# A change to a kernel

A Trainium2 kernel in raw Bass. Each change is traced through the code before it is run; then its result is given, and at the end why.

## The inputs

From the reference program:

~~~python
kernel_name = 'mk_adaln_d2_jaxref_r8_f7e1dc'
~~~

The reference program's inputs, by name, type and shape:

~~~text
L0_attn_hidden_states: float32 [2, 1024, 256]
L0_attn_in_proj_w: float32 [1024, 256]
L0_attn_conv_w: float32 [512, 4]
L0_attn_conv_b: float32 [512]
L0_attn_x_proj_w: float32 [48, 512]
L0_attn_dt_proj_w: float32 [512, 16]
L0_attn_dt_proj_b: float32 [512]
L0_attn_A_log: float32 [512, 16]
L0_attn_D: float32 [512]
L0_attn_out_proj_w: float32 [256, 512]
L0_ffn_router_w: float32 [8, 256]
L0_ffn_gate_w: float32 [8, 688, 256]
L0_ffn_up_w: float32 [8, 688, 256]
L0_ffn_down_w: float32 [8, 256, 688]
L0_c: float32 [2, 256]
L0_wmod: float32 [256, 1536]
L1_attn_Wq: float32 [3, 256, 256]
L1_attn_Wk: float32 [3, 256, 256]
L1_attn_Wv: float32 [3, 256, 256]
L1_attn_fc_w: float32 [256, 256]
L1_attn_fc_b: float32 [256]
L1_ffn_norm1_w: float32 [256]
L1_ffn_norm2_w: float32 [256]
L1_ffn_wq: float32 [256, 2048]
L1_ffn_wk: float32 [256, 512]
L1_ffn_wv: float32 [256, 512]
L1_ffn_wo: float32 [2048, 256]
L1_ffn_gate_w: float32 [256, 8]
L1_ffn_w1: float32 [8, 256, 512]
L1_ffn_w3: float32 [8, 256, 512]
L1_ffn_w2: float32 [8, 512, 256]
L1_c: float32 [2, 256]
L1_wmod: float32 [256, 1536]
~~~

## The kernel

This version passes the check below. Parts that the changes do not touch are left out, as marked.

~~~python
from contextlib import ExitStack, contextmanager
import numpy as np
import concourse.bass as bass
from concourse import mybir
P = 128
F32 = mybir.dt.float32
BF16 = mybir.dt.bfloat16
F32R = mybir.dt.float32r
I32 = mybir.dt.int32
U32 = mybir.dt.uint32
ALU = mybir.AluOpType
ACT = mybir.ActivationFunctionType
AX_X = mybir.AxisListType.X
B, L, D = 2, 1024, 256
NT = B * L // P
TB = L // P
KC = D // P
EPS = 1e-5
DI, NS, DTR, DC = 512, 16, 16, 4
CD = DI // P
EXP = 8
SLOT_TILES = 2 * NT + EXP - 1
# ... lines 23 to 26 left out
class Own:
    def __init__(self, eng, sem):
        self.eng, self.sem, self.base, self.n = eng, sem, 0, 0
    def mark(self, ins):
        ins.then_inc(self.sem, 1)
        self.n += 1
# ... lines 33 to 49 left out
def flat(ap):
    return ap.rearrange("p a b -> p (a b)")
# ... lines 52 to 84 left out
def modulation(nc, g, layer, c_in, wmod, first=None):
    ctx = ExitStack()
    with ctx:
        sb = lambda n, s, d=F32: ctx.enter_context(nc.sbuf_tensor(f"m{layer}_{n}", s, d))
        sem = lambda n: ctx.enter_context(nc.semaphore(f"m{layer}_{n}"))
        cT, sc, w = sb("cT", [P, KC, B]), sb("sc", [P, KC, B]), sb("w", [P, KC, 6 * D])
        sign, size = sb("sign", [P, B, 2, D]), sb("size", [P, B, 2, D])
        s_in, s_silu, s_mm, s_raw = g.mod_sems
        s_own = sem("own")
# ... lines 94 to 97 left out
        def _(sp):
            with nc.allow_non_contiguous_dma(reason="256 values"):
                for b in range(B):
                    for k in range(KC):
                        sp.dma_start(cT[:, k, b:b + 1], c_in[b, k * P:(k + 1) * P].rearrange("(p a) -> p a", a=1)).then_inc(s_in, 16)
            sp.dma_start(w[:, :, :], wmod.rearrange("(k p) n -> p k n", p=P)).then_inc(s_in, 16)
# ... lines 104 to 112 left out
        def _(act):
            act.wait_ge(s_in, (layer + 1) * LOADED)
            act.activation(sc[:, :, :], cT[:, :, :], ACT.Silu).then_inc(s_silu, 1)
            act_sqrt(act, g.nrm, g, 1)
            for b in range(B):
                act.wait_ge(s_mm, layer * B + b + 1)
                act.activation(mod[:, b, :], ps[:, 4 * b:4 * b + 3, :].rearrange("p a n -> p (a n)"),
                               ACT.Copy).then_inc(s_raw, 1)
        @block.tensor
        def _(pe):
            pe.wait_ge(s_silu, layer + 1)
# ... lines 124 to 130 left out
        def _(dve):
# ... lines 132 to 135 left out
            dve.wait_ge(s_raw, (layer + 1) * B)
# ... lines 137 to 147 left out
def mamba(nc, g, w_in, conv_w, conv_b, xproj, dtw, dtb, a_log, dskip, w_out):
    ctx = ExitStack()
    with ctx:
        sb = lambda n, s, d=F32: ctx.enter_context(nc.sbuf_tensor(f"mb_{n}", s, d))
        sem = lambda n: ctx.enter_context(nc.semaphore(f"mb_{n}"))
# ... lines 153 to 164 left out
        xn = bb[:, 0:2, :].rearrange("p a (t d) -> p (a t) d", d=D)
# ... lines 166 to 172 left out
        parts = sb("parts", [96, L], BF16)
        dbx, h = sb("dbx", [P, 2, L]), sb("h", [P, 2, L])
        s_in = sem("in")
        s_own = sem("own")
        s_sel = sem("sel")
        s_pad = sem("pad")
        s_am = sem("am")
        s_xn = sem("xn")
# ... lines 181 to 184 left out
        s_xd, s_parts = sem("xd"), sem("parts")
# ... lines 186 to 192 left out
        s_op, s_res = sem("op"), sem("res")
# ... lines 194 to 197 left out
        def _(sp):
# ... lines 199 to 204 left out
            for dst, src in loads:
                sp.dma_start(dst, src).then_inc(s_in, 16)
            sp.wait_ge(s_in, 16 * len(loads))
        LOADED = 160
        @block.vector
        def _(dve):
# ... lines 211 to 213 left out
            dve.memset(xp[:, :, 0:DC - 1], 0.0).then_inc(s_pad, 1)
            with dve.Fori(0, B) as b, own.turn(b, B, TB + 1 + CD * 2 + 4 + CD + CD * (NS + 1) + TB):
# ... lines 216 to 222 left out
                dve.tensor_tensor(xn, xn, over(modvec(mod, b, SA), TB), ALU.add).then_inc(s_xn, 1)
                for k in range(CD):
                    dve.wait_ge(s_tap, b * CD + k + 1)
                    for tap in range(DC - 1):
                        ins = dve.scalar_tensor_tensor(xc[:, k, :], xp[:, k, tap:tap + L], cw[:, k, tap:tap + 1],
# ... lines 228 to 239 left out
                dve.tensor_tensor(parts[64:96, :], rest, mid[:, :], ALU.subtract).then_inc(s_parts, 1)
# ... lines 241 to 247 left out
                with dve.Fori(0, CD) as k, own.turn(k, CD, NS + 1):
# ... lines 249 to 265 left out
                    dve.tensor_tensor(xk, xk, flat(z[:, ds(k), :]), ALU.mult).then_inc(s_gated, 1)
                for j in range(TB):
                    dve.wait_ge(s_op, b * TB + j + 1)
                    if j:
                        dve.wait_ge(s_res, 1 + b * TB + j)
                    xj = flat(x[:, ds(b * TB + j), :])
                    own(dve.tensor_tensor(h[:, 0, 0:D], ps[:, j, 0:D], modvec(mod, b, GA), ALU.mult))
                    dve.tensor_tensor(xj, xj, h[:, 0, 0:D], ALU.add).then_inc(s_res, 1)
                dve.wait_ge(s_res, 1 + b * TB + TB)
        @block.scalar
        def _(act):
            act.wait_ge(s_in, LOADED)
            act.activation(sel[:, :], sel_f[:, :], ACT.Copy).then_inc(s_sel, 1)
            act.activation(am[:, :, :], am[:, :, :], ACT.Exp).then_inc(s_am, 1)
            act.wait_ge(s_am, 1)
            act.activation(am[:, :, :], am[:, :, :], ACT.Copy, scale=-1.0).then_inc(s_am, 1)
            act.wait_ge(s_am, 2)
            act.wait_ge(s_pad, 1)
            with act.Fori(0, B) as b:
                for q in range(4):
                    act.wait_ge(s_tr, b * 4 + q + 1)
                    act.activation(hT[:, q // 2, (q % 2) * 512:(q % 2) * 512 + 512], ps[:, q, :], ACT.Copy).then_inc(s_hT, 1)
                for e in range(16):
                    act.wait_ge(s_ip, b * 16 + e + 1)
                    c, t = e // 2, e % 2
                    if c < CD:
                        act.activation(xp[:, c, DC - 1 + t * 512:DC - 1 + (t + 1) * 512], ps[:, e % 8, :],
                                       ACT.Copy).then_inc(s_xp, 1)
                    else:
                        act.activation(z[:, c - CD, t * 512:(t + 1) * 512], ps[:, e % 8, :], ACT.Silu).then_inc(s_z, 1)
                    if c < CD and t:
                        act.wait_ge(s_xp, b * 8 + e + 1)
                        act.activation(xc[:, c, :], xp[:, c, DC - 1:], ACT.Identity, bias=cb[:, c:c + 1],
                                       scale=cw[:, c, DC - 1:DC]).then_inc(s_tap, 1)
                for k in range(CD):
                    act.wait_ge(s_conv, b * CD + k + 1)
                    act.activation(xa[:, k, :], xc[:, k, :], ACT.Silu).then_inc(s_xa, 1)
# ... lines 303 to 306 left out
                for k in range(CD):
                    act.wait_ge(s_abs, b * CD + k + 1)
                    act.activation(abs_v[:, k, :], abs_v[:, k, :], ACT.Exp, scale=-1.0).then_inc(s_exp, 1)
# ... lines 310 to 313 left out
                for n in range(0, NS, 2):
                    act.wait_ge(s_bps, b * NS + n + 1)
                    act.activation(bb[:, n, :], pair(n % 4), ACT.Copy).then_inc(s_bb[0], 1)
                for half in s_bb:
                    act.wait_ge(half, (b + 1) * HALF)
                with act.Fori(0, CD) as k:
                    act.wait_ge(s_gated, 1 + b * CD + k)
                    for n in range(NS):
# ... lines 322 to 324 left out
                        act.activation(pair(2 + n % 2), flat(xp[:, ds(k), DC - 1:]), ACT.Exp,
                                       scale=flat(am[:, ds(k), n:n + 1])).then_inc(s_da, 1)
# ... lines 327 to 338 left out
        def _(pe):
            pe.wait_ge(s_in, LOADED)
            pe.wait_ge(s_sel, 1)
            with pe.Fori(0, B) as b:
                pe.wait_ge(s_xn, b + 1)
                pe.wait_ge(s_res, 1 + b * TB)
# ... lines 345 to 381 left out
                with pe.Fori(0, CD) as k:
                    for half in s_bb:
                        pe.wait_ge(half, (b + 1) * HALF)
                    def c_row(n, t, at):
                        pe.wait_ge(s_g, 1 + 2 * at + (t + 1 if n else 0))
                        pe.matmul(ps[:, t, :], sel[:, NS + n:NS + n + 1].to_broadcast([96, P]),
                                  parts[:, t * 512:(t + 1) * 512], start=True, stop=True).then_inc(s_c, 1)
# ... lines 389 to 421 left out
        names = "abc"[:len(shape)]
        return v.rearrange("p (" + " ".join(names) + ") -> p " + " ".join(names), **dict(zip(names[:-1], shape[:-1])))
def spread(ap, n):
    p, d = ap.shape
    return ap.rearrange("p (d a) -> p d a", a=1).to_broadcast([p, d, n])
# ... lines 427 to 434 stand in the diff
        sb = lambda n, s, d=F32: ctx.enter_context(nc.sbuf_tensor(f"e{layer}_{n}", s, d))
        sem = lambda n: g.moe_sems[n]
        x, mod, ps, ident = g.x, g.mod, g.ps, g.ident
        FB = 1 if F <= 512 else 2
        FN = F // FB
# ... lines 440 to 443 left out
        S = SLOT_TILES
        W = D + EXP
        RING = 4
        NG = NT // 4
        ROWS = B * L
        wg, wu = sb("wg", [P, EXP, KC, F]), sb("wu", [P, EXP, KC, F])
        wd = sb("wd", [P, EXP, NF, D])
        xn = sb("xn", [P, NT, W])
        nrm = norm_buffers(sb, f"e{layer}_n")
# ... lines 453 to 459 stand in the diff
        c = Carve(work[:, :])
        xTg = c([2, KC, 4 * P])
        c = Carve(work[:, :])
        xT, hT = c([2, KC * P]), c([2, NF * P])
        hid = sb("hid", [P, 2 * F + 2 * D])
        c = Carve(hid[:, :])
        sg, hh, yo = c([F]), c([F]), c([2, D])
        c = Carve(hid[:, :])
        lg, tk, hot, incl = c([EXP, NT]), c([EXP, NT]), c([2, EXP, NT]), c([EXP, NT])
        posr, slot, hs2, cmp = c([EXP, NT]), c([EXP, NT]), c([2, EXP, NT]), c([EXP, NT])
        wsum = c([2, EXP, NT])
        c = Carve(hid[:, :])
        cmpt, idv, id1, pad = c([S, EXP - 1]), c([2, S]), c([S]), c([S])
# ... lines 473 to 479 stand in the diff
        top, ex, den, prob = sb("top", [P, 2, NT]), sb("ex", [P, NT]), sb("den", [P, NT]), sb("prob", [P, 2, NT])
        slotf, tilef, inf = sb("slotf", [P, 2 * NT]), sb("tilef", [P, 2 * NT]), sb("inf", [P, 2 * NT])
# ... lines 482 to 487 stand in the diff
        warm = sb("warm", [P, 1])
        modT = sb("modT", [P, 4 * KC]) if hs is None else None
# ... lines 490 to 497 stand in the diff
        s_tr, s_xT, s_lg, s_lgT, s_bt = sem("tr"), sem("xT"), sem("lg"), sem("lgT"), sem("bt")
# ... lines 499 to 505 stand in the diff
        NIN = 2 + (norm_w is not None)
        WPER = 16 * (3 + (FULL < NF))
        @block.sync
        def _(sp):
            sp.dma_start(cst[:, :], g.d["moec"]).then_inc(s_in, 16)
# ... lines 511 to 518 stand in the diff
                sp.dma_start(wd[:, e, 0:FULL, :], down_w[e, 0:FULL * P].rearrange("(c p) d -> p c d", p=P)).then_inc(s_w[e], 16)
                if FULL < NF:
                    sp.dma_start(wd[0:F - FULL * P, e, FULL, :], down_w[e, FULL * P:F]).then_inc(s_w[e], 16)
            weights(0)
            weights(1)
            if hs is None:
                sp.wait_ge(s_xn, 1)
            else:
                sp.wait_ge(s_nrm, NG)
            sp.dma_start(rows[0:ROWS, 0:D].rearrange("(j p) d -> p j d", p=P), xn[:, :, 0:D]).then_inc(s_rows, 16)
            sp.wait_ge(s_wt, 1)
            with nc.allow_non_contiguous_dma(reason="8 weights of a token"):
                sp.dma_start(rows[0:ROWS, D:W].rearrange("(j p) d -> p j d", p=P), xn[:, :, D:W]).then_inc(s_rows, 16)
# ... lines 532 to 546 stand in the diff
                for b in range(B):
                    v = slice(b * TB, (b + 1) * TB)
                    pool.tensor_tensor(res[:, v, :], hs[:, v, :], over(mod[:, b, GB * D:(GB + 1) * D], TB),
                                       ALU.mult).then_inc(s_pad, 1)
                    pool.wait_ge(s_pad, b + 1)
                    ins = pool.tensor_tensor(x[:, v, :], x[:, v, :], res[:, v, :], ALU.add)
                ins.then_inc(s_res, 1)
            pool.wait_ge(s_rows, 16 * 3)
            pool.wait_ge(s_ids, 1)
            def gather(i):
                pool.indirect_dma_start(xin[:, i % RING, :], None, rows[:, :],
# ... lines 558 to 574 stand in the diff
            for r in range(NG):
                act.wait_ge(s_tr, r + 1)
                if r >= 2:
                    act.wait_ge(s_lg, r - 1)
                if hs is None:
                    act.wait_ge(s_modT, 1)
                for k in range(KC):
                    if hs is None:
                        q = (r // (NG // B)) * 2 * KC + k
                        ins = act.activation(xTg[:, r % 2, k, :], ps[:, 2 * (r % 2) + k, :], ACT.Identity,
                                             bias=modT[:, q + KC:q + KC + 1], scale=modT[:, q:q + 1])
                    else:
                        ins = act.activation(xTg[:, r % 2, k, :], ps[:, 2 * (r % 2) + k, :], ACT.Copy)
                ins.then_inc(s_xT, 1)
                if r >= 1:
                    act.wait_ge(s_lg, r)
                    if r >= 3:
                        act.wait_ge(s_bt, r - 2)
                    act.activation(lgT[:, (r - 1) % 2, :], ps[0:EXP, 4 + (r - 1) % 2, :], ACT.Copy).then_inc(s_lgT, 1)
            act.wait_ge(s_lg, NG)
            act.wait_ge(s_bt, NG - 2)
            act.activation(lgT[:, (NG - 1) % 2, :], ps[0:EXP, 4 + (NG - 1) % 2, :], ACT.Copy).then_inc(s_lgT, 1)
# ... lines 597 to 605 stand in the diff
                    act.wait_ge(s_h, i)
                act.activation(sg.rearrange("p (a n) -> p a n", a=FB), ps[:, 0:FB, 0:FN], ACT.Silu).then_inc(s_sg, 1)
                act.wait_ge(s_thp, i + 1)
                if i >= 2:
                    act.wait_ge(s_y, i - 1)
                for a in range(2):
                    n = HALF if a == 0 else NF - HALF
                    ins = act.activation(hT[:, i % 2, a * HALF * P:(a * HALF + n) * P], ps[:, 4 + a, 0:n * P], ACT.Copy)
                ins.then_inc(s_hts, 1)
        @block.tensor
        def _(pe):
            if hs is None:
                for b in range(B):
# ... lines 619 to 624 left out
            pe.wait_ge(s_in, 16 * NIN)
            def turn(r):
# ... lines 627 to 629 left out
                for k in range(KC):
                    for t in range(4):
                        tr = pe.transpose(ps[:, 2 * (r % 2) + k, t * P:(t + 1) * P],
                                          xn[:, 4 * r + t, k * P:(k + 1) * P], ident[:, :])
                tr.then_inc(s_tr, 1)
            def logits(r):
# ... lines 636 to 638 left out
                for k in range(KC):
                    mm = pe.matmul(ps[0:EXP, 4 + r % 2, :], rw[:, k, :], xTg[:, r % 2, k, :], start=(k == 0), stop=(k == KC - 1))
                mm.then_inc(s_lg, 1)
            def back(r):
                pe.wait_ge(s_lgT, r + 1)
                if r == 0 and hs is None:
                    pe.wait_ge(s_modT, 1)
                for t in range(4):
                    tr = pe.transpose(ps[:, 6, (4 * r + t) * EXP:(4 * r + t + 1) * EXP], lgT[:, r % 2, t * P:(t + 1) * P],
                                      ident[0:EXP, 0:EXP])
# ... lines 649 to 662 left out
            pe.wait_ge(s_v0, 1)
# ... lines 664 to 676 left out
            def gate_up(i, e):
# ... lines 678 to 688 left out
                mm.then_inc(s_gu, 1)
# ... lines 690 to 718 left out
        def _(dve):
# ... lines 720 to 731 left out
            else:
                dve_rstd(dve, own, hs, nrm, g, 1, True)
                dve.wait_ge(s_in, 16 * NIN)
                own.wait()
                for j in range(NT):
                    ins = dve.scalar_tensor_tensor(xn[:, j, 0:D], hs[:, j, :], rstd[:, j:j + 1], nwb[:, :], ALU.mult, ALU.mult)
                    if j % 4 == 3:
                        ins.then_inc(s_nrm, 1)
            dve.wait_ge(s_in, 16 * NIN)
# ... lines 741 to 744 left out
            if hs is None:
                for b in range(B):
                    h = xn[:, b * TB:(b + 1) * TB, 0:D]
                    dve.wait_ge(s_tr, (b + 1) * NG // B)
                    own(dve.tensor_tensor(h, h, over(mod[:, b, CB * D:(CB + 1) * D], TB), ALU.mult))
                    ins = dve.tensor_tensor(h, h, over(mod[:, b, SB * D:(SB + 1) * D], TB), ALU.add)
                ins.then_inc(s_xn, 1)
            col = lambda ap: ap.rearrange("p (e j) -> p e j", e=EXP)
            byj = lambda ap: ap.rearrange("p e j -> p j e")
            dve.wait_ge(s_bt, NG)
            own(dve.tensor_copy(lg, ps[:, 6, 0:P].rearrange("p (j e) -> p e j", e=EXP)))
            for k in range(2):
                own(dve.tensor_reduce(top[:, k, :], byj(lg), AX_X, ALU.max))
                own(dve.tensor_tensor(tk, lg, over(top[:, k, :], EXP), ALU.is_equal))
                own(dve.tensor_tensor(tk, tk, spread(e8, NT), ALU.mult))
                own(dve.tensor_reduce(den[:, :], byj(tk), AX_X, ALU.max))
                own(dve.tensor_tensor(hot[:, k, :, :], spread(e8, NT), over(den[:, :], EXP), ALU.is_equal))
# ... lines 762 to 769 left out
            for k in range(2):
                own.mark(dve.tensor_tensor(wsum[:, k, :, :], hot[:, k, :, :], over(prob[:, k, :], EXP), ALU.mult))
            own.wait()
            if hs is None:
                dve.wait_ge(s_xn, 1)
            dve.tensor_tensor(xn[:, :, D:W], byj(wsum[:, 0, :, :]), byj(wsum[:, 1, :, :]), ALU.add).then_inc(s_wt, 1)
            dve.wait_ge(s_rank, 1)
            own(dve.tensor_tensor_scan(flat(incl), segm, ps[:, 7, P:2 * P], 0.0, ALU.mult, ALU.add))
            own.mark(dve.tensor_tensor(posr, incl, col(ps[:, 7, P:2 * P]), ALU.subtract))
            own(dve.tensor_tensor(cmp, incl[:, :, NT - 1:NT].to_broadcast([P, EXP, NT]), over(row16, EXP), ALU.is_gt))
            own.mark(dve.tensor_tensor(posr, posr, col(ps[:, 7, 0:P]), ALU.add))
            own(dve.tensor_reduce(cnt[:, :], cmp, AX_X, ALU.add))
            own(dve.tensor_tensor_scan(first8[:, 1:EXP], ones[:, 0:EXP - 1], cnt[:, 0:EXP - 1], 0.0, ALU.mult, ALU.add))
            own(dve.scalar_tensor_tensor(slot, spread(first8[:, :], NT), float(P), posr, ALU.mult, ALU.add))
            for k in range(2):
                own.mark(dve.tensor_tensor(hs2[:, k, :, :], hot[:, k, :, :], slot, ALU.mult))
            own.wait()
            for k in range(2):
                own.mark(dve.tensor_reduce(slotf[:, k * NT:(k + 1) * NT], byj(hs2[:, k, :, :]), AX_X, ALU.add))
            own.wait()
            own(dve.tensor_scalar(tilef[:, :], slotf[:, :], 1.0 / P, 0.5 / P - 0.5, ALU.mult, ALU.add))
# ... lines 791 to 797 stand in the diff
            own.wait()
            dve.wait_ge(s_oht, 1)
            for k in range(2):
                own.mark(dve.tensor_tensor(v[:, 1, k * NT:(k + 1) * NT, :], oht[:, k * NT:(k + 1) * NT, :], spread(jcol, S), ALU.mult))
            own.wait()
            for q in range(4):
                dve.tensor_tensor(ohs[:, 8 * q:8 * q + 8, :], over(iota, 8), spread(inf[:, 8 * q:8 * q + 8], P),
                                  ALU.is_equal).then_inc(s_ohs, 1)
            own(dve.tensor_tensor(cmpt, spread(row40, EXP - 1), over(first8[:, 1:EXP], S), ALU.is_ge))
            own(dve.tensor_reduce(texp_f[:, :], cmpt, AX_X, ALU.add))
# ... lines 808 to 818 stand in the diff
            own(dve.tensor_tensor(ohe[:, :, :], over(e8, S), spread(texp_f[:, :], EXP), ALU.is_equal))
            def take_x(i):
                dve.wait_ge(s_xtp, i + 1)
                if i >= 2:
                    dve.wait_ge(s_gu, i - 1)
                dve.tensor_copy(xT[:, i % 2, :], ps[:, 7, 0:D]).then_inc(s_xts, 1)
                dve.wait_ge(s_xin[i % RING], 16 * (i // RING + 1))
                if i > 0:
                    dve.wait_ge(s_ws, i)
                own(dve.tensor_tensor(wsel[:, :], xin[:, i % RING, D:W], ohe[:, i, :], ALU.mult))
# ... lines 829 to 835 stand in the diff
                dve.wait_ge(s_ws, i + 1)
                dve.scalar_tensor_tensor(yo[:, i % 2, :], ps[:, 6, 0:D], wcol[:, i:i + 1], yo[:, i % 2, :],
                                         ALU.mult, ALU.mult).then_inc(s_ys, 1)
            def hidden(i):
                dve.wait_ge(s_sg, i + 1)
                if i > 0:
                    dve.wait_ge(s_thp, i)
                dve.tensor_tensor(hh.rearrange("p (a n) -> p a n", a=FB), sg.rearrange("p (a n) -> p a n", a=FB),
                                  ps[:, 2:2 + FB, 0:FN], ALU.mult).then_inc(s_h, 1)
            take_x(0)
            for i in range(S):
                if i + 1 < S:
                    take_x(i + 1)
                hidden(i)
# ... lines 850 to 855 stand in the diff
    with ctx:
        sb = lambda n, s, d=F32: ctx.enter_context(nc.sbuf_tensor(f"a1_{n}", s, d))
        sem = lambda n: ctx.enter_context(nc.semaphore(f"a1_{n}"))
        x, mod, ps, ident = g.x, g.mod, g.ps, g.ident
        SCALE = 1.0 / float(np.sqrt(np.float32(D)))
        w = {n: sb("w" + n, [P, KC, AH * D]) for n in "qkv"}
# ... lines 862 to 865 left out
        hT = [sb("hT" + half, [P, KC, L], F32R) for half in ("hi", "lo")]
        wh = [sb("w" + half, [P, 3, KC, D], F32R) for half in ("hi", "lo")]
        qT, kT = ([sb(n + half, [P, 2, KC, L], F32R) for half in ("hi", "lo")] for n in ("qT", "kT"))
        v = sb("v", [P, 2, TB, D])
        e = sb("e", [P, 2, L])
        xn = flat(e[:, :, :]).rearrange("p (a b) -> p a b", a=TB)
# ... lines 872 to 874 left out
        eh = [sb("e" + half, [P, RING, L], F32R) for half in ("hi", "lo")]
# ... lines 876 to 879 left out
        s_in, s_own, s_xn = sem("in"), sem("own"), sem("xn")
# ... lines 881 to 886 left out
        s_aT, s_res = sem("aT"), sem("res")
        block = ctx.enter_context(nc.Block())
# ... lines 889 to 891 left out
        def pair(i):
            return flat(ps[:, 2 * i:2 * i + 2, :])
# ... lines 894 to 905 left out
        def _(sp):
            for n, src in (("q", wq), ("k", wk), ("v", wv)):
                sp.dma_start(w[n][:, :, :], src.rearrange("(k p) n -> p k n", p=P)).then_inc(s_in, 16)
            sp.dma_start(fw[:, :, :], fc_w.rearrange("(k p) n -> p k n", p=P)).then_inc(s_in, 16)
            sp.dma_start(fb[:, :], fc_b).then_inc(s_in, 16)
            sp.dma_start(ones[:, :], g.d["ones"][0:1, :]).then_inc(s_in, 16)
            sp.wait_ge(s_in, 96)
        @block.tensor
        def _(pe):
            pe.sem_inc(s_av, 1)
            pe.wait_ge(s_in, 96)
# ... lines 917 to 936 left out
            def unit_free(b, n):
                if n >= 2:
                    pe.wait_ge(s_free, b * UNITS + n - 1)
                    kind, h, i = todo[n - 2]
# ... lines 941 to 965 left out
            with pe.Fori(0, B) as b:
# ... lines 967 to 974 left out
                pe.wait_ge(s_res, 1 + b * TB)
# ... lines 976 to 995 left out
        def _(act):
            act.sem_inc(s_aT, 1)
            act.wait_ge(s_in, 96)
            with act.Fori(0, B) as b:
# ... lines 1000 to 1004 left out
                for q in range(4):
                    act.wait_ge(s_tr, b * 4 + q + 1)
                    act.activation(hT[HI][:, q // 2, (q % 2) * 512:(q % 2) * 512 + 512], ps[:, 4 + q, :], ACT.Copy).then_inc(s_hT, 1)
                for n, (kind, h, i) in enumerate(todo):
                    act.wait_ge(s_unit, b * (UNITS + 1) + n + 1)
                    if kind == "proj":
# ... lines 1011 to 1016 left out
                        act.activation(dst, pair(n % 2), ACT.Copy).then_inc(s_free, 1)
                    else:
# ... lines 1019 to 1027 left out
                        act.activation(eh[HI][:, (h * TB + i) % RING, :], e[:, i % 2, :], ACT.Copy).then_inc(s_eh, 1)
                        if i == 1 and h + 1 < AH:
                            high_weights(h + 1)
                for k in range(KC):
                    act.wait_ge(s_av, 1 + (b + 1) * AH * TB)
                    act.activation(aT[:, k, :], pair(2 + k), ACT.Copy).then_inc(s_aT, 1)
        @block.vector
        def _(dve):
            own = Own(dve, s_own)
            dve.sem_inc(s_res, 1)
            st, mean, var, sd, rstd, t = nrm
            with dve.Fori(0, B) as b, own.turn(b, B, TB + 1 + AH * TB * 4 + TB):
# ... lines 1040 to 1045 left out
                dve.tensor_tensor(xn[:, :, :], xn[:, :, :], over(modvec(mod, b, SA), TB), ALU.add).then_inc(s_xn, 1)
# ... lines 1047 to 1074 left out
                for j in range(TB):
                    dve.wait_ge(s_unit, (b + 1) * (UNITS + 1))
                    if j >= 2:
                        dve.wait_ge(s_res, 1 + b * TB + j - 1)
                    xj = flat(x[:, ds(b * TB + j), :])
                    own(dve.tensor_tensor(t1[:, j % 2, :], ps[:, j // 2, (j % 2) * D:(j % 2 + 1) * D], modvec(mod, b, GA), ALU.mult))
                    dve.tensor_tensor(xj, xj, t1[:, j % 2, :], ALU.add).then_inc(s_res, 1)
                dve.wait_ge(s_res, 1 + b * TB + TB)
        @block.gpsimd
        def _(pool):
            with pool.Fori(0, B) as b:
                def low_weights(h):
                    pool.wait_ge(s_wh, b * AH + h + 1)
                    for i, n in enumerate("qkv"):
                        ins = pool.tensor_tensor(wh[LO][:, i, :, :], w[n][:, :, h * D:(h + 1) * D], wh[HI][:, i, :, :].bitcast(F32),
# ... lines 1090 to 1099 left out
def attn2(nc, g, hs, norm_w, wq, wk, wv, wo):
    ctx = ExitStack()
    with ctx:
        sb = lambda n, s, d=F32: ctx.enter_context(nc.sbuf_tensor(f"a2_{n}", s, d))
        sem = lambda n: ctx.enter_context(nc.semaphore(f"a2_{n}"))
        x, mod, ps, ident = g.x, g.mod, g.ps, g.ident
        SCALE = 1.0 / float(np.sqrt(HD))
# ... lines 1107 to 1120 left out
        xn = e[:, 1, 0:2, :].rearrange("p a (b d) -> p (a b) d", d=D)
# ... lines 1122 to 1173 left out
        ring = [x for x in steps if x[0] in ("turn", "out")]
# ... lines 1175 to 1190 left out
        def _(dve):
            own = Own(dve, s["own"])
            dve.sem_inc(s["hs"], 1)
# ... lines 1194 to 1206 left out
            with dve.Fori(0, B) as b, own.turn(b, B, KV * (REP * TB + TB)):
                for j in range(TB):
                    c = b * TB + j
                    ins = dve.scalar_tensor_tensor(xn[:, j, :], flat(hs[:, ds(c), :]), rstd[:, ds(c)], nwb[:, :], ALU.mult, ALU.mult)
                ins.then_inc(s["xn"], 1)
# ... lines 1212 to 1229 left out
                def body(kv, follows):
# ... lines 1231 to 1249 left out
                    for what, i, h in steps:
# ... lines 1251 to 1276 left out
                        elif what == "out":
                            hj = flat(hs[:, ds(b * TB + i), :])
                            dve.wait_ge(s["wo"], it * TB + i + 1)
                            dve.tensor_tensor(hj, ps[:, bank[what, i, h], 0:D], hj, ALU.add).then_inc(s["hs"], 1)
# ... lines 1281 to 1284 left out
        def _(pool):
            with pool.Fori(0, B) as b:
                def add(it, i):
                    pool.wait_ge(s["rot"], it * NPROJ + i + 1)
                    pool.tensor_tensor(r1[:, i % 2, :], r1[:, i % 2, :], r2[:, i % 2, :], ALU.add).then_inc(s["sum"], 1)
# ... lines 1290 to 1314 left out
        def _(act):
# ... lines 1316 to 1318 left out
            with act.Fori(0, B) as b:
                def high_weights(it, c):
                    at = (slice(None), slice(None), slice(c * WPIECE, (c + 1) * WPIECE))
                    act.wait_ge(s["w"], (it + 1) * 48)
                    act.activation(wh[HI][at], w_s[at], ACT.Copy).then_inc(s["whigh"], 1)
                for c in range(WPIECES):
                    high_weights(b * KV, c)
                for q in range(4):
                    act.wait_ge(s["tr"], b * 4 + q + 1)
                    act.activation(hT[HI][:, q // 2, (q % 2) * 512:(q % 2) * 512 + 512], ps[:, q, :], ACT.Copy).then_inc(s["hT"], 1)
                def high(it, i):
                    act.wait_ge(s["sum"], it * NPROJ + i + 1)
                    act.activation(qT[HI][:, i, :] if i < REP else kT[HI][:, :], r1[:, i % 2, :], ACT.Copy).then_inc(s["high"], 1)
                for i in range(NPROJ):
                    high(b * KV, i)
                def body(kv, follows):
                    it = b * KV + kv
                    act.wait_ge(s["unit"], it * UNITS + NPROJ + 1)
                    act.activation(flat(v[HI][:, :, :]), pair(NPROJ % 2), ACT.Copy).then_inc(s["v"], 1)
                    def exponentials(i, h):
# ... lines 1339 to 1343 left out
                        act.activation(e[:, i % 2, h, 0:(i + 1) * P], pair(n % 2, (i + 1) * P), ACT.Exp, bias=nb[:, q:q + 1],
                                       scale=SCALE, accum_out=sm[:, q:q + 1]).then_inc(s["e"], 1)
                    for what, i, h in act_steps:
# ... lines 1347 to 1352 left out
                        elif what == "turn":
                            k = i * (i + 1) // 2 + h
                            act.wait_ge(s["tp"], it * BLOCKS + k + 1)
                            act.activation(eT[HI][:, k % 3, :], ps[:, bank[what, i, h], :], ACT.Copy).then_inc(s["eT"], 1)
                        elif what == "value" and h == i:
# ... lines 1358 to 1360 left out
                            act.activation(ao[:, i % 2, :, :].rearrange("p a b -> p (a b)"), ps[:, 6, :], ACT.Copy).then_inc(s["ao"], 1)
                key_heads(act, b, body)
        @block.tensor
        def _(pe):
            pe.wait_ge(s["cst"], 1)
            with pe.Fori(0, B) as b:
                pe.wait_ge(s["xn"], b + 1)
                pe.wait_ge(s["hs"], 1 + b * KV * TB)
# ... lines 1369 to 1398 left out
                def body(kv, follows):
# ... lines 1400 to 1421 left out
                    def ring_free(r):
                        if r == 0:
                            pe.wait_ge(s["hs"], 1 + it * TB)
                        if r >= 3:
# ... lines 1426 to 1428 left out
                            else:
                                pe.wait_ge(s["hs"], 1 + it * TB + i + 1)
# ... lines 1431 to 1471 left out
def program(nc, d, out):
    g = Shared()
    ctx = ExitStack()
    with ctx:
# ... lines 1476 to 1479 left out
        g.s_var, g.s_sd = (ctx.enter_context(nc.semaphore(n)) for n in ("var", "sd"))
        g.s_io = ctx.enter_context(nc.semaphore("io"))
        g.mod_sems = [ctx.enter_context(nc.semaphore(f"mod_{n}")) for n in ("in", "silu", "mm", "raw")]
        g.moe_sems = {n: ctx.enter_context(nc.semaphore(f"moe_{n}")) for n in MOE_SEMS}
# ... lines 1484 to 1496 left out
        with hsctx:
            hs = hsctx.enter_context(nc.sbuf_tensor("hs", [P, NT, D], F32))
            attn2(nc, g, hs, d["n1"], d["wq"], d["wk"], d["wv"], d["wo"])
            moe(nc, g, 1, 512, d["router1"], d["g1"], d["u1"], d["d1"], hs, d["n2"], out)
def kernel(**inputs):
    import concourse.bacc as _bacc
    from concourse.bass_utils import run_bass_kernel_spmd as _run
    a = {k: np.asarray(v) for k, v in inputs.items()}
    T = np.ascontiguousarray
    chunked = lambda v: T(v.reshape(CD, P).T)
    xp = a["L0_attn_x_proj_w"]
    host = {
        "hidden": T(a["L0_attn_hidden_states"].reshape(B * L, D)),
        "ident": np.eye(P, dtype=np.float32),
        "sel": np.tile(np.eye(32, dtype=np.float32), (3, 1)),
        "c0": T(a["L0_c"]), "wmod0": T(a["L0_wmod"]), "c1": T(a["L1_c"]), "wmod1": T(a["L1_wmod"]),
        "w_in": T(a["L0_attn_in_proj_w"].T), "conv_w": T(a["L0_attn_conv_w"]), "conv_b": chunked(a["L0_attn_conv_b"]),
        "xproj": T(np.concatenate([xp[DTR:], xp[:DTR]], 0).T), "dtw": T(a["L0_attn_dt_proj_w"].T),
# ... lines 1515 to 1517 left out
    k = np.arange
    row16 = (k(NT) * P).astype(np.float32)
    row16[0] = -1
    wide = lambda v: T(np.broadcast_to(v.reshape(1, -1).astype(np.float32), (P, v.size)))
    freq = np.float32(1.0) / np.power(np.float32(1e6), k(0, HD, 2, dtype=np.float32) / np.float32(HD))
    ang = (k(L, dtype=np.float32)[:, None] * freq[None, :]).T
    host.update({
        "cos": np.concatenate([np.cos(ang), np.cos(ang)], 0).astype(np.float32),
        "sin": np.concatenate([np.sin(ang), -np.sin(ang)], 0).astype(np.float32),
        "mask": np.where(k(P)[None, :] > k(P)[:, None], np.float32(-3e38), np.float32(0)).astype(np.float32),
        "ones": np.ones((P, P), np.float32),
# ... lines 1529 to 1535 stand in the diff
        "n1": T(a["L1_ffn_norm1_w"]), "n2": T(a["L1_ffn_norm2_w"]),
        "wq": T(a["L1_ffn_wq"]), "wk": T(a["L1_ffn_wk"]), "wv": T(a["L1_ffn_wv"]), "wo": T(a["L1_ffn_wo"]),
        "q1": T(a["L1_attn_Wq"].transpose(2, 0, 1).reshape(D, AH * D)),
        "k1": T(a["L1_attn_Wk"].transpose(2, 0, 1).reshape(D, AH * D)),
        "v1": T(a["L1_attn_Wv"].transpose(2, 0, 1).reshape(D, AH * D)),
        "fcw": T(a["L1_attn_fc_w"].T), "fcb": T(a["L1_attn_fc_b"].reshape(1, D)),
    })
    nc = _bacc.Bacc("TRN2", target_bir_lowering=False, num_devices=1)
    d = {k: nc.dram_tensor(f"in_{k}", v.shape, mybir.dt.from_np(v.dtype), kind="ExternalInput").ap() for k, v in host.items()}
    out = nc.dram_tensor("out_x", (B * L, D), F32, kind="ExternalOutput").ap()
    program(nc, d, out)
    r = _run(nc, [{f"in_{k}": v for k, v in host.items()}], core_ids=[0])
    return r.results[0]["out_x"].reshape(B, L, D)
~~~

## The check

Each version is built for the chip and then run in the instruction-level simulator with its race detector on. The run must end, and the outputs must be finite and agree with the reference within bounds. A version can fail by a data race, a semaphore race, a deadlock, NaN or inf, wrong values, a read of memory that it has not written, or a refusal by the build. The simulator fills memory that was never written with NaN and refuses most reads of bytes that still belong to an earlier tile. The race detector takes semaphore waits and drains, with what follows from them, as order. Queue order serves between TensorE's matmuls and transposes, except in the row-tile case below; on another engine it does not order a compute instruction's write after an earlier compute instruction's read, whatever the distance. It also counts as data races, when nothing orders them, two engines on one PSUM bank and 32-partition quadrant, reads included; two matmuls from different row tiles of one tiling mode into one bank and quadrant; and two Pool instructions in which different Q7 cores both read or both write the same 16 partitions, the cores being counted from each operand's start partition. A wait on an engine's compute instruction covers its earlier compute instructions. Most reads of SBUF or PSUM bytes last written under another tensor's name are refused, padding included.

## Change 1, to the kernel above

~~~diff
--- before.py
+++ after.py
@@ -427,8 +427,8 @@
 MOE_SEMS = ("in", "acc", "rows", "pad", "own", "nrm", "xn", "wt", "cols", "modT", "res", "tr", "xT", "lg", "lgT",
             "bt", "exd", "ex", "m", "rank", "oht", "v0", "ohs", "id", "ids", "texp", "xtp", "xts", "ws", "gu",
             "sg", "h", "thp", "hts", "y", "ys", "end",
-            *(f"w{e}" for e in range(EXP)))
-MOE_CONST = 4 * P + SLOT_TILES + EXP + 2 * NT + 2
+            *(f"w{e}" for e in range(EXP)), *(f"part{r}" for r in range(4)), "sum")
+MOE_CONST = 4 * P + SLOT_TILES + EXP + 2 * NT + 3
 def moe(nc, g, layer, F, router, gate_w, up_w, down_w, hs=None, norm_w=None, out=None):
     ctx = ExitStack()
     with ctx:
@@ -453,7 +453,7 @@
         cst = sb("cst", [P, MOE_CONST])
         c = Carve(cst[:, :])
         tri, ones, segm, iota = c([P]), c([P]), c([P]), c([P])
-        row40, e8, row16, jcol, p1, padrow = c([S]), c([EXP]), c([NT]), c([NT]), c([1]), c([1])
+        row40, e8, row16, jcol, p1, padrow = c([S]), c([EXP]), c([NT]), c([NT]), c([2]), c([1])
         trib = sb("trib", [P, 2, P], BF16)
         rw = sb("rw", [P, KC, EXP])
         work = sb("work", [P, max(2 * (KC + NF) * P, 2 * KC * 4 * P)])
@@ -473,7 +473,7 @@
         xin = sb("xin", [P, RING, W])
         lgT = xin[0:EXP, :, :].rearrange("p a b -> p (a b)")[:, 0:2 * 4 * P].rearrange("p (a b) -> p a b", a=2)
         m = sb("m", [P, EXP, NT], BF16)
-        scr = x[:, :, :].rearrange("p a b -> p (a b)") if hs is None else sb("scr", [P, NT * D])[:, :]
+        scr = flat(xn[:, :, :]) if hs is None else sb("scr", [P, NT * D])[:, :]
         c = Carve(scr)
         ohs, oht = c([2 * NT, P], BF16), c([2 * NT, S], BF16)
         v = c([2, 2 * NT, S], BF16)
@@ -482,6 +482,7 @@
         cnt, first8 = sb("cnt", [P, EXP]), sb("first8", [P, EXP])
         ohe = sb("ohe", [P, S, EXP])
         texp_f, texp = sb("texp_f", [P, S]), sb("texp", [P, S], I32)
+        sids = sb("sids", [P, S], U32)
         idf, ids, isb = sb("idf", [P, S]), sb("ids", [P, S], U32), sb("isb", [P, S])
         wsel, wcol = sb("wsel", [P, EXP]), sb("wcol", [P, S])
         gbd = sb("gbd", [P, D])
@@ -490,8 +491,9 @@
         nwb = sb("nwb", [P, D]) if norm_w is not None else None
         res = scr.rearrange("p (a b) -> p a b", a=NT)
         rows = nc.dram_tensor(f"e{layer}_rows", [ROWS + P, W], F32, kind="Internal").ap()
-        acc = nc.dram_tensor(f"e{layer}_acc", [ROWS + P, D], F32, kind="Internal").ap()
-        s_in, s_acc, s_rows, s_pad = sem("in"), sem("acc"), sem("rows"), sem("pad")
+        parts = nc.dram_tensor(f"e{layer}_parts", [2 * ROWS + P, D], F32, kind="Internal").ap()
+        both = wg[:, :, :, :].rearrange("p a b c -> p (a b c)")[:, 0:NT * 2 * D].rearrange("p (j k d) -> p j k d", j=NT, k=2)
+        s_in, s_rows, s_pad = sem("in"), sem("rows"), sem("pad")
         s_w = [sem(f"w{e}") for e in range(EXP)]
         s_own, s_nrm, s_xn, s_wt = sem("own"), sem("nrm"), sem("xn"), sem("wt")
         s_cols, s_modT, s_res = sem("cols"), sem("modT"), sem("res")
@@ -499,7 +501,8 @@
         s_exd, s_ex, s_m, s_rank = sem("exd"), sem("ex"), sem("m"), sem("rank")
         s_oht, s_v0, s_ohs, s_id, s_ids, s_texp = sem("oht"), sem("v0"), sem("ohs"), sem("id"), sem("ids"), sem("texp")
         s_xin = [ctx.enter_context(nc.semaphore(f"e{layer}_xin{r}")) for r in range(RING)]
-        s_add = ctx.enter_context(nc.semaphore(f"e{layer}_add"))
+        s_part, s_sum = [sem(f"part{r}") for r in range(NG)], sem("sum")
+        s_put = [ctx.enter_context(nc.semaphore(f"e{layer}_put{q}")) for q in range(2)]
         s_xtp, s_xts, s_ws, s_gu, s_sg, s_h = sem("xtp"), sem("xts"), sem("ws"), sem("gu"), sem("sg"), sem("h")
         s_thp, s_hts, s_y, s_ys, s_end = sem("thp"), sem("hts"), sem("y"), sem("ys"), sem("end")
         block = ctx.enter_context(nc.Block())
@@ -511,8 +514,6 @@
             sp.dma_start(rw[:, :, :], router.rearrange("(k p) e -> p k e", p=P)).then_inc(s_in, 16)
             if norm_w is not None:
                 sp.dma_start(nwb[:, :], norm_w.rearrange("(a n) -> a n", a=1).to_broadcast([P, D])).then_inc(s_in, 16)
-            if hs is None:
-                sp.dma_start(acc[0:ROWS, :].rearrange("(j p) d -> p j d", p=P), x[:, :, :]).then_inc(s_acc, 16)
             def weights(e):
                 sp.dma_start(wg[:, e, :, :], gate_w[e].rearrange("(k p) f -> p k f", p=P)).then_inc(s_w[e], 16)
                 sp.dma_start(wu[:, e, :, :], up_w[e].rearrange("(k p) f -> p k f", p=P)).then_inc(s_w[e], 16)
@@ -532,15 +533,18 @@
             sp.dma_start(rows[ROWS:ROWS + P, :], xn[:, 0, :]).then_inc(s_rows, 16)
             for e in range(2, EXP):
                 weights(e)
-                if e == 3 and hs is not None:
-                    sp.wait_ge(s_res, 1)
-                    sp.dma_start(acc[0:ROWS, :].rearrange("(j p) d -> p j d", p=P), x[:, :, :]).then_inc(s_acc, 16)
-            sp.wait_ge(s_add, 16 * S)
-            if out is None:
-                sp.dma_start(x[:, :, :], acc[0:ROWS, :].rearrange("(j p) d -> p j d", p=P)).then_inc(s_end, 16)
-            else:
-                sp.dma_start(out, acc[0:ROWS, :]).then_inc(s_end, 16)
-            sp.wait_ge(s_end, 16)
+            sp.wait_ge(s_gu, S)
+            sp.wait_ge(s_put[0], 16 * ((S + 1) // 2))
+            sp.wait_ge(s_put[1], 16 * (S // 2))
+            for r in range(NG):
+                sp.dma_start(both[:, 4 * r:4 * r + 4, :, :],
+                             parts[4 * r * 2 * P:(4 * r + 4) * 2 * P, :].rearrange("(j p k) d -> p j k d", p=P, k=2)).then_inc(s_part[r], 16)
+            if out is not None:
+                for r in range(NG):
+                    sp.wait_ge(s_sum, r + 1)
+                    sp.dma_start(out[4 * r * P:(4 * r + 4) * P, :].rearrange("(j p) d -> p j d", p=P),
+                                 x[:, 4 * r:4 * r + 4, :]).then_inc(s_end, 16)
+                sp.wait_ge(s_end, 16 * NG)
         @block.gpsimd
         def _(pool):
             if hs is not None:
@@ -558,17 +562,14 @@
                                         bass.IndirectOffsetOnAxis(ap=ids[:, i:i + 1], axis=0)).then_inc(s_xin[i % RING], 16)
             for i in range(RING):
                 gather(i)
-            pool.wait_ge(s_acc, 16)
             for i in range(S):
                 if i + RING < S:
                     pool.wait_ge(s_xtp, i + 1)
                     pool.wait_ge(s_ws, i + 1)
                     gather(i + RING)
                 pool.wait_ge(s_ys, i + 1)
-                if i > 0:
-                    pool.wait_ge(s_add, 16 * i)
-                pool.indirect_dma_start(acc[:, :], bass.IndirectOffsetOnAxis(ap=ids[:, i:i + 1], axis=0),
-                                        yo[:, i % 2, :], None, compute_op=ALU.add).then_inc(s_add, 16)
+                pool.indirect_dma_start(parts[:, :], bass.IndirectOffsetOnAxis(ap=sids[:, i:i + 1], axis=0),
+                                        yo[:, i % 2, :], None).then_inc(s_put[i % 2], 16)
         @block.scalar
         def _(act):
             act_sqrt(act, nrm, g, 1)
@@ -597,9 +598,10 @@
             act.wait_ge(s_exd, 1)
             act.activation(ex[:, :], ex[:, :], ACT.Exp).then_inc(s_ex, 1)
             act.wait_ge(s_in, 16 * NIN)
-            act.activation(warm[:, :], p1, ACT.Silu)
+            act.activation(warm[:, :], p1[:, 0:1], ACT.Silu)
             act.wait_ge(s_oht, 1)
-            act.activation(v[:, 0, :, :], oht[:, :, :], ACT.Copy, scale=p1).then_inc(s_v0, 1)
+            act.activation(v[:, 0, 0:NT, :], oht[:, 0:NT, :], ACT.Copy, scale=p1[:, 0:1])
+            act.activation(v[:, 0, NT:2 * NT, :], oht[:, NT:2 * NT, :], ACT.Copy, scale=p1[:, 1:2]).then_inc(s_v0, 1)
             for i in range(S):
                 act.wait_ge(s_gu, i + 1)
                 if i > 0:
@@ -791,7 +793,7 @@
             own(dve.tensor_scalar(tilef[:, :], tilef[:, :], 12582912.0, -12582912.0, ALU.add, ALU.add))
             own.mark(dve.scalar_tensor_tensor(inf[:, :], tilef[:, :], -float(P), slotf[:, :], ALU.mult, ALU.add))
             if hs is None:
-                dve.wait_ge(s_acc, 16)
+                dve.wait_ge(s_rows, 16 * 3)
             else:
                 dve.wait_ge(s_res, 1)
             dve.tensor_tensor(oht[:, :, :], over(row40, 2 * NT), spread(tilef[:, :], S), ALU.is_equal).then_inc(s_oht, 1)
@@ -808,11 +810,15 @@
             dve.tensor_copy(texp[:, :], texp_f[:, :]).then_inc(s_texp, 1)
             dve.wait_ge(s_id, 1)
             own(dve.tensor_copy(flat(idv), ps[:, 0, 0:2 * S]))
-            own(dve.scalar_tensor_tensor(id1, idv[:, 1, :], float(P), idv[:, 0, :], ALU.mult, ALU.add))
+            own(dve.scalar_tensor_tensor(id1, idv[:, 1, :], float(2 * P), idv[:, 0, :], ALU.mult, ALU.add))
             own(dve.tensor_scalar(pad, id1, 0.0, padrow, ALU.is_equal, ALU.mult))
             own(dve.scalar_tensor_tensor(idf[:, :], id1, -1.0, pad, ALU.add, ALU.add))
-            dve.tensor_copy(ids[:, :], idf[:, :]).then_inc(s_ids, 1)
-            own.mark(dve.tensor_scalar(isb[:, :], idf[:, :], float(L), None, ALU.is_ge))
+            own.mark(dve.tensor_copy(sids[:, :], idf[:, :]))
+            own(dve.tensor_scalar(isb[:, :], idf[:, :], 0.5, -0.25, ALU.mult, ALU.add))
+            own(dve.tensor_scalar(isb[:, :], isb[:, :], 12582912.0, -12582912.0, ALU.add, ALU.add))
+            dve.tensor_copy(ids[:, :], isb[:, :]).then_inc(s_ids, 1)
+            dve.wait_ge(s_ids, 1)
+            own.mark(dve.tensor_scalar(isb[:, :], idf[:, :], float(2 * L), None, ALU.is_ge))
             dve.wait_ge(s_texp, 1)
             own.mark(dve.tensor_scalar(texp_f[:, :], texp_f[:, :], -1.0, float(EXP), ALU.mult, ALU.add))
             own.wait()
@@ -829,7 +835,7 @@
                 dve.tensor_reduce(wcol[:, i:i + 1], wsel[:, :], AX_X, ALU.add).then_inc(s_ws, 1)
             def take_y(i):
                 if i >= 2:
-                    dve.wait_ge(s_add, 16 * (i - 1))
+                    dve.wait_ge(s_put[i % 2], 16 * (i // 2))
                 own(dve.scalar_tensor_tensor(yo[:, i % 2, :], gbd[:, :], isb[:, i:i + 1], mod[:, 0, GB * D:(GB + 1) * D],
                                              ALU.mult, ALU.add))
                 dve.wait_ge(s_y, i + 1)
@@ -850,6 +856,11 @@
                 if i > 0:
                     take_y(i - 1)
             take_y(S - 1)
+            for r in range(NG):
+                four = slice(4 * r, 4 * r + 4)
+                dve.wait_ge(s_part[r], 16)
+                own(dve.tensor_tensor(x[:, four, :], x[:, four, :], both[:, four, 0, :], ALU.add))
+                dve.tensor_tensor(x[:, four, :], x[:, four, :], both[:, four, 1, :], ALU.add).then_inc(s_sum, 1)
     g.norms += 1
 def attn1(nc, g, wq, wk, wv, fc_w, fc_b):
     ctx = ExitStack()
@@ -1529,7 +1540,7 @@
         "moec": np.concatenate([
             (k(P)[:, None] < k(P)[None, :]).astype(np.float32), np.ones((P, P), np.float32),
             wide(k(P) % NT > 0), wide(k(P)), wide(k(SLOT_TILES)), wide(EXP - k(EXP)), wide(row16), wide(k(NT)),
-            (k(P) + 1).astype(np.float32).reshape(P, 1), (B * L + 1 + k(P)).astype(np.float32).reshape(P, 1)], 1),
+            (2 * k(P)[:, None] + np.array([[1, 2]])).astype(np.float32), (2 * B * L + 1 + k(P)).astype(np.float32).reshape(P, 1)], 1),
         "router0": T(a["L0_ffn_router_w"].T), "g0": T(a["L0_ffn_gate_w"].transpose(0, 2, 1)),
         "u0": T(a["L0_ffn_up_w"].transpose(0, 2, 1)), "d0": T(a["L0_ffn_down_w"].transpose(0, 2, 1)),
         "router1": T(a["L1_ffn_gate_w"]), "g1": T(a["L1_ffn_w1"]), "u1": T(a["L1_ffn_w3"]), "d1": T(a["L1_ffn_w2"]),
~~~

### Trace

1. Hunks in order.
- `MOE_SEMS` gains `part0..3` and `sum`; `MOE_CONST` grows by 1.
- `p1` becomes 2 columns.
- Layer 0 (`hs is None`): `scr` moves from `x` to `flat(xn)`; `ohs`, `oht`, `v`, `res` follow.
- New `sids` [P, S] U32.
- DRAM `acc` becomes `parts` [2·2048+128, 256]; `both` aliases `wg`; `s_acc` is dropped.
- `s_add` becomes `s_put[0..1]`; new `s_part`, `s_sum`.
- SP: both copies into `acc` removed; the tail waits `s_gu`, `s_put`, loads `both`, stores `out` from `x`.
- Pool: waits on `s_acc`, `s_add` removed; plain scatter into `parts` by `sids`.
- ACT: `v[:, 0]` written in two halves.
- DVE: `s_acc` wait becomes `s_rows` 48; new id arithmetic; `take_y` waits `s_put`; final adds into `x`.
- Host: `p1` = 2p+1, 2p+2; `padrow` = 4097+p.

2. Constants. S = 2·16+8−1 = 39, NG = 4. Carve: 512+39+8+16+16+2+1 = 594. `MOE_CONST` = 512+39+8+32+3 = 594. The host concatenation has the same widths.

3. `scr` over `xn`: does it fit? `xn` is 16·264·4 = 16896 B a partition. `ohs` 32·128·2 = 8192, `oht` 32·39·2 = 2496, `v` 2·32·39·2 = 4992; sum 15680 B. `res` as [P,16,264] is used only under `hs is not None`, where `scr` stays [P, 4096]. The views keep the tensor name `xn`. SBUF grows by 156+4 B; the total cannot be formed.

4. Are the readers of `xn` finished before `oht` overwrites it? `oht` lies at bytes 8192 to 10688, `ohs` 0 to 8192, `v` 10688 to 15680.
- SP reads `xn` in three DMAs, each `.then_inc(s_rows, 16)`. DVE does `wait_ge(s_rows, 16 * 3)` before `oht`; 48 is the full count of all three, and Pool waits for the same value.
- PE transposes read `xn`: DVE passed `wait_ge(s_bt, NG)`; `back` follows `s_lgT`, `s_lg`, `s_xT`, `s_tr`, so all `turn(r)` are complete.
- DVE's own `xn[:, :, D:W]` write raises `s_wt`, SP waits on it before its second DMA, and that DMA is inside the 48.
- ACT writes `v[:, 0]` after `wait_ge(s_oht, 1)`, which follows the `s_rows` wait.
Can the wait deadlock? The DMAs need `s_xn` and `s_wt`, both raised earlier on DVE. The gathers read DRAM `rows`, not `xn`. Closed by the `s_rows` wait.

5. Id arithmetic. For token t = j·128+p, choice k: `v[:,0]` = 2p+1+k, `v[:,1]` = j, so `id1` = 256j+2p+1+k and `idf` = 2t+k. Empty slot at partition p: `id1` = 0, `pad` = 4097+p, `idf` = 4096+p, at most 4223 < 4224 rows. Are the bf16 values exact? The largest is 2·127+2 = 256; integers up to 256 are exact in bf16. `oht` halves 0:16 and 16:32 match `slotf[:, k*NT:(k+1)*NT]`. The matmul forming `idv` is left out (lines 664 to 676).
Gather index: `0.5·idf − 0.25`, rounded with 12582912. idf = 10 gives 4.75 → 5; idf = 11 gives 5.25 → 5; no ties. Pad: 4096 → 2047.75 → 2048; 4097 → 2048.25 → 2048; 4223 → 2111.25 → 2111, inside 2176 rows, written by `rows[ROWS:ROWS + P, :]`. Repeated source rows are legal. `isb` = idf ≥ 2048 means t ≥ 1024 = L, batch 1.

6. DVE neighbours in that hunk. `own(...)` is left out; its use as mark-and-wait is seen beside `own.mark`/`own.wait`. `sids` reads `idf` after `own(idf)`. The first `isb` write is waited, which covers `sids`. `tensor_copy(ids, isb)` reads `isb`, and the next instruction overwrites it: `dve.wait_ge(s_ids, 1)` stands between. Pool's `wait_ge(s_ids, 1)` is a wait on a later DVE instruction than the `sids` copy, so the scatter's index read is ordered.

7. ACT halves. The two activations write disjoint ranges of `v`; only the second raises `s_v0`. A wait on an engine's compute instruction covers its earlier compute instructions, so `pe.wait_ge(s_v0, 1)` covers both. `p1[:, 1:2]` is a [P,1] fp32 scale loaded under `s_in`, waited just above.

8. `s_put` by hand. Scatter i raises `s_put[i % 2]`. `take_y(2)` waits `s_put[0]` ≥ 16 (scatter 0); `take_y(3)` waits `s_put[1]` ≥ 16 (scatter 1); `take_y(20)` waits ≥ 160 (scatters 0..18, ten); `take_y(38)` waits ≥ 304 (0..36, nineteen). Can a later scatter fill the count? Scatter i needs `s_ys` ≥ i+1, raised after that wait, so each semaphore has one DMA in flight. Totals: 20 even → 320 = 16·(40//2); 19 odd → 304 = 16·(39//2). These are SP's waits. They are per-layer semaphores, starting at 0.

9. Removed `pool.wait_ge(s_add, 16 * i)`: scatters i and i+1 may overlap. Real rows 2t+k occur once overall. Pad rows 4096+p repeat across tiles: do two adjacent tiles have an empty slot on one partition? Expert tiles fill from partition 0, so padding lies in an expert's last tile; adjacent tiles of different experts with padding need a one-tile expert. Trailing unused tiles matter more: used tiles = Σ ceil(cnt_e/128) over 4096 assignments, from 32 to 39. `row16[0] = -1` gives every expert at least one tile. Each expert wastes about half a tile, so about 36 tiles are used and tiles 36, 37, 38 are all padding. Every partition there has `idf` = 4096+p.

10. Follow scatters 37 and 38. Scatter 37 is issued after `s_ys` ≥ 38, scatter 38 after `s_ys` ≥ 39. `take_y(38)` waits `s_put[0]` ≥ 304, scatter 36 only. Nothing waits on `s_put[1]` = 304 before SP's tail. Pool's other waits in the loop are `s_xtp`, `s_ws`, skipped for i ≥ 35; through PE and DVE they reach `s_xin`, not the scatter i−1. The Trainium skill, DMA: Bandwidth & Descriptors, states that two DMAs through the same engine or queue are not ordered. Both write `parts` rows 4096..4223. Even 38 used tiles leave tile 38 empty beside a partly empty tile 37. In the old code the `s_add` wait serialized these. This is a write-write access to DRAM with no order; values are unharmed, since pad rows are never read back.

11. Tail. `both` needs 16·2·256 = 8192 floats of `wg` (layer 1: 8·2·512 = 8192). `wait_ge(s_gu, S)` orders it after the gate matmuls. Row index (j p k) = 256j+2p+k = 2t+k matches; rows 0..4095 are all written. `s_part` and `s_sum` are shared across layers yet waited at 16 and r+1, like `s_rows` at 48; the resetting lines are left out. The adds wait `s_part[r]`, and `own` separates the two. Groups touch disjoint `x` slices. Layer 1's Pool update of `x` is covered by `dve.wait_ge(s_res, 1)`.

12. Weighing. Shapes, indices, bf16 exactness and counts close. One fault stays open: consecutive scatters write the pad rows of `parts` with no wait between them, for nearly any routing, first in layer 0 and at the latest on the trailing tiles. It changes no output, so it appears only as a data race on DRAM. The forecast is a data race.

Verdict before the run: it fails with a data race (chance of passing: 30 in 100).

### Result

The version failed with a data race.

~~~text
RaceCondition: Single-core race (core 0)
WRITE(e0_parts) without proper synchronization with prior op WRITE(e0_parts) that updates e0_put0 to 304, but this WRITE only waited on e0_put0 >= 288. Both are SDMA packets (numbered per (queue, engine) ring, over the whole run, in the order their producers registered them): prior is packet #75 on SWDGE queue 0 (qPoolDynamic) engine 8; current is packet #76 on SWDGE queue 0 (qPoolDynamic) engine 8: same ring (engine 8), but no packet from #75 up to (not including) #76 carries DMB or WB, and a bit on the later packet itself orders nothing before it. Remedy: DMB or WB on the earlier packet (or  [cut]
Prior Instruction I-2685 :  PL DMACopy out=[dt.float32@e0_parts_set:[[256, 4224], [1, 256]]] in=[dt.float32@e0_hid_set+1376:[[1888, 128], [1, 256]], dt.uint32@e0_sids_set+36:[[39, 128], [1, 1]], R[Pool_last_index_2683]] queue=qPoolDynamic mode=Copy oob_is_err=True cce_op=AluOpType.bypass single_packet=False ant_dge_precooked=False  update:S[e0_put0]+=16
Current Instruction I-2689 :  PL DMACopy out=[dt.float32@e0_parts_set:[[256, 4224], [1, 256]]] in=[dt.float32@e0_hid_set+1632:[[1888, 128], [1, 256]], dt.uint32@e0_sids_set+37:[[39, 128], [1, 1]], R[Pool_last_index_2687]] queue=qPoolDynamic mode=Copy oob_is_err=True cce_op=AluOpType.bypass single_packet=False ant_dge_precooked=False  update:S[e0_put1]+=16
~~~

## Trying a fix

Steps 9 and 10 found this: prior I-2685 is scatter 36 (`e0_sids_set+36`, `e0_put0` to 304), current I-2689 is scatter 37, whose order reaches only 288, scatter 34. A repair can supply scatter i-1's full count before scatter i; Pool's loop serves both layers. The message is cut at its remedy.

~~~diff
--- before.py
+++ after.py
@@ -569,4 +569,6 @@
                     gather(i + RING)
                 pool.wait_ge(s_ys, i + 1)
+                if i > 0:
+                    pool.wait_ge(s_put[(i - 1) % 2], 16 * ((i + 1) // 2))
                 pool.indirect_dma_start(parts[:, :], bass.IndirectOffsetOnAxis(ap=sids[:, i:i + 1], axis=0),
                                         yo[:, i % 2, :], None).then_inc(s_put[i % 2], 16)
~~~

Before scatter 37 Pool now waits for `s_put[0]` at 304, and before scatter 38 for `s_put[1]` at 304, so no two scatters are in flight together. The next increment of the waited semaphore is issued by Pool after the wait, and the previous scatter needs nothing further, so neither a semaphore race nor a deadlock arises. No memory is added. The risk left is a hidden fault in the tail, the semaphore resets or layer 1, which had not yet run. Chance of passing: 85 in 100.

The patched version passed the check.

The run confirms that ordering each scatter after the previous one removes the race, and that layer 1 and the tail pass too; the patched version was not run on a chip. The patch cures the fault, since adjacent tiles can share pad rows for some routing. It gives up the overlap of two scatters that the split `s_put` allowed. Giving `padrow` a column per tile, with a larger `parts`, is another place to mend; the gather index is formed from the same `idf`, so it would have to be kept inside `rows`.

## Why change 1 failed

The rule, from the Trainium skill's DMA: Bandwidth & Descriptors: on one queue or ring a later DMA's write is not ordered after an earlier DMA's write; a wait for the earlier DMA's full completion count orders them. Before the change, `pool.wait_ge(s_add, 16 * i)` serialized the scatters that shared pad rows.

Only the checker objects: `both` loads rows 0 to 4095, so the raced rows are never read (not run on a chip).

The trace in hindsight. Steps 9 and 10 decided it, and they hold: the removed `s_add` wait, the shared pad rows, and `take_y` waits that cover only scatter i−2.

Step 9's "about 36 tiles are used" was a guess. The message names scatters 36 and 37, not step 10's 37 and 38; with no report on 35 and 36, likely 37 tiles are used and tile 36 is partly filled, so that step 9's "tiles 36, 37, 38 are all padding" is likely wrong for tile 36.

Steps 5 (`idv` matmul), 6 (`own`) and 11 (reset of `s_part`, `s_sum`) rested on left-out lines. The patched version keeps those uses and passes, which settles them in the simulator. No second fault showed.

To carry over. When a change removes the wait that serialized indirect scatters, list every destination row that two in-flight scatters can both name, dummy rows for empty slots included, and check that a completion wait separates them or that the rows differ per scatter.
